# A change to a kernel

A Trainium2 kernel in raw Bass. Each change is traced through the code before it is run; then its result is given, and at the end why.

## The kernel

This version passes the check below. Parts that the changes do not touch are left out, as marked.

~~~python
from contextlib import ExitStack
import concourse.bass as bass
from concourse import mybir
F32 = mybir.dt.float32
F16 = mybir.dt.float16
BF16 = mybir.dt.bfloat16
I32 = mybir.dt.int32
I16 = mybir.dt.int16
ALU = mybir.AluOpType
ACT = mybir.ActivationFunctionType
AX = mybir.AxisListType
ENGINE = mybir.EngineType
P = 128
D = 128
HEADS = 8
CH = D // HEADS
ROW = HEADS * (CH + 1)
# ... lines 18 to 29 left out
class Shapes:
    def __init__(self, n_nodes, n_edges):
        self.n = n_nodes
        self.nb = -(-n_nodes // P)
        self.last = n_nodes - (self.nb - 1) * P
# ... lines 35 to 38 left out
        assert self.tiles % 2 == 0
# ... lines 40 to 43 left out
        assert self.cut <= 512 and self.nc <= 16384 and self.nb * self.w <= SLOT
# ... lines 45 to 47 left out
        assert self.csteps <= 2048
        self.strides = -(-self.csteps // STRIDE)
        self.groups = -(-(self.pairs + self.nb - 1) // 2)
        self.padded = -(-self.groups // 16) * 16
    def rows(self, b):
        return P if b < self.nb - 1 else self.last
# ... lines 54 to 56 left out
    def up(self, step=1):
        self.n += step
        return self.sem, step
    def at(self, value):
        return self.base + value
class Net:
    def __init__(self, nc, ctx, s, io, out):
        self.nc, self.ctx, self.s, self.io, self.out = nc, ctx, s, io, out
        self.psum = ctx.enter_context(nc.psum_tensor("psum", [P, 8, 512], F32))
# ... lines 66 to 69 left out
    def sb(self, scope, name, shape, dt=F32, side="left"):
        self.names += 1
        return scope.enter_context(self.nc.sbuf_tensor(f"{name}_{self.names}", shape, dt, side=side))
    def dram(self, name, shape, dt=F32):
        return self.nc.dram_tensor(name, shape, dt, kind="Internal").ap()
    def flag(self, name, gathers=False):
        if self.free[gathers]:
            sem, base = self.free[gathers].pop()
        else:
            self.names += 1
            sem, base = self.ctx.enter_context(self.nc.semaphore(f"{name}_{self.names}")), 0
        self.held.append((gathers, Signal(sem, base)))
        return self.held[-1][1]
    def stage_over(self):
        for gathers, x in self.held:
            self.free[gathers].append((x.sem, x.base + x.n))
# ... lines 86 to 88 left out
    def values(self, engine, row, lo, hi, top):
        _, values = self.nc.values_load_multi_w_load_instructions(
            row[:, lo:hi], engines=[engine], min_val=0, max_val=top,
            skip_runtime_bounds_check_because="the tables are clamped to this range on the chip")
        return list(values)
class Registers:
    def __init__(self, k, engine, row, n, top, at_once=8):
        self.k, self.engine, self.row, self.n, self.top, self.at_once = k, engine, row, n, top, at_once
        self.ready = {}
        self.fill(0)
    def fill(self, i):
        if i < self.n:
            hi = min(self.n, i + self.at_once)
            self.ready.update(zip(range(i, hi), self.k.values(self.engine, self.row, i, hi, self.top)))
    def at(self, i):
        if i % self.at_once == 0:
            self.fill(i + self.at_once)
        return self.ready.pop(i)
    def take(self, i):
        self.fill(i + self.at_once)
        return [self.ready.pop(j) for j in range(i, min(i + self.at_once, self.n))]
class Path:
    def __init__(self, k, scope, name, last, every, src_table, dst_table, shift, windows, nsteps):
        self.k, self.last, self.every, self.src_table, self.dst_table = k, last, every, src_table, dst_table
        self.shift, self.windows = shift, windows
        self.tiles, self.width = last.shape[0] // every, src_table.shape[1]
# ... lines 115 to 129 left out
    def sync(self, e):
        io = self.k.io
        e.dma_start(self.win[:, :, :].rearrange("p t v -> p (t v)"), self.last.partition_broadcast(P)).then_inc(*self.loaded.up(16))
        e.dma_start(self.tile_no[:, :], io["c_tile_no"][0:self.tiles].partition_broadcast(P)).then_inc(*self.loaded.up(16))
# ... lines 134 to 158 left out
    def gpsimd(self, e):
        for c in range(self.nch):
            e.wait_ge(self.indexed.sem, self.indexed.at(c + 1))
            for to, table in ((self.src, self.src_table), (self.dst, self.dst_table)):
                e.indirect_dma_start(
                    to[:, c, :], None, table, bass.IndirectOffsetOnAxis(ap=self.index[:, c:c + 1], axis=0)).then_inc(*self.fetched.up(16))
class CountTables:
# ... lines 166 to 177 left out
    def stage(self, scope):
        k, s, n = self.k, self.k.s, self.k.s.csteps
        self.kb = -(-s.tiles // P)
        self.last = s.tiles - (self.kb - 1) * P
        self.cuts = [(lo, min(n, lo + 397)) for lo in range(0, n, 397)]
# ... lines 183 to 193 left out
        self.before = sb("before", [P, kb, n], F16)
# ... lines 195 to 198 left out
        self.fill, self.early = sb("c_fill", [1, s.strides], I32), sb("c_early", [1, s.strides])
# ... lines 200 to 208 left out
    def sync(self, e):
        io, kb, last, tiles = self.k.io, self.kb, self.last, self.k.s.tiles
        full = (kb - 1) * P
        e.dma_start(self.tile_no[:, :], io["c_tile_no"].partition_broadcast(P)).then_inc(*self.numbers_here.up(16))
        e.dma_start(self.step[:, :], io["c_step"]).then_inc(*self.numbers_here.up(16))
        e.wait_ge(self.blank.sem, self.blank.at(2))
        for rows, of, here in ((self.dst, io["dst_rows"], self.dst_here), (self.src, io["src_rows"], self.src_here)):
            for j in range(2):
                e.dma_start(rows[:, j, 0:kb - 1, :],
                                    of[j:j + full, :].rearrange("(b p) e -> p b e", p=P)).then_inc(*here.up(16))
                e.dma_start(rows[0:last, j, kb - 1, :], of[j + full:j + tiles, :]).then_inc(*here.up(16))
        e.dma_start(self.iota[:, :], io["c_iota"].partition_broadcast(P)).then_inc(*self.tables_here.up(16))
        e.dma_start(self.far[:, :], io["c_far"].partition_broadcast(P)).then_inc(*self.tables_here.up(16))
    def vector(self, e):
# ... lines 223 to 234 left out
        assert s.w == 5
# ... lines 236 to 256 left out
        for j, (what, op) in enumerate(((P - 1, ALU.bitwise_and), (7, ALU.logical_shift_right))):
# ... lines 258 to 269 left out
        for to, of in ((self.lows, self.iota), (self.keys, self.far)):
            e.tensor_copy(to[:, :, :], of[:, :].rearrange("p (n o) -> p n o", o=1)
                               .to_broadcast([P, of.shape[1], 2])).then_inc(*v.up())
        for c, (lo, hi) in enumerate(self.cuts):
# ... lines 274 to 289 left out
        e.wait_ge(self.emptied.sem, self.emptied.at(len(self.cuts)))
        self.places(e)
    def places(self, e):
        s, v = self.k.s, self.v
        assert STRIDE * PAIRS == 32 and SLOT == 128
# ... lines 295 to 298 left out
        e.tensor_scalar(self.fill[:, :], self.window[:, ::STRIDE], 3, None, ALU.logical_shift_right).then_inc(*v.up())
# ... lines 300 to 303 left out
        for to, more in ((self.clear, 1), (self.pair, PAIRS - 1)):
            e.tensor_scalar(to[:, :], self.fill[:, :], float(more), None, ALU.add).then_inc(*v.up())
        e.tensor_scalar(self.early[:, :], self.fill[:, :], 1.0, float(wide * (s.fills - 1)),
# ... lines 307 to 311 left out
        e.scalar_tensor_tensor(self.early[:, :], self.fill[:, :], float(wide), self.early[:, :],
# ... lines 313 to 319 left out
    def tensor(self, e):
# ... lines 321 to 323 left out
        for c, (lo, hi) in enumerate(self.cuts):
# ... lines 325 to 328 left out
            for q, parts in ((0, (0,)), (1, (1,)), (2, (2, 3)), (3, ())):
# ... lines 330 to 332 left out
                for i, (b, rows) in enumerate(terms):
                    deep = P if b < kb - 1 else self.last
                    last = e.matmul(bank[at + q][0:rows.shape[1], 0:few], rows[0:deep, :],
                                    self.before[0:deep, b, lo:hi], start=i == 0, stop=i == len(terms) - 1)
                last.then_inc(*self.summed.up())
        e.wait_ge(self.emptied.sem, self.emptied.at(len(self.cuts)))
        e.wait_ge(self.lows_kept.sem, self.lows_kept.at(len(self.cuts)))
    def scalar(self, e):
        for c, (lo, hi) in enumerate(self.cuts):
            e.wait_ge(self.summed.sem, self.summed.at(4 * c + 1))
            e.activation(self.low[:, lo:hi], self.k.bank[4 * (c % 2)][:, 0:hi - lo], ACT.Copy).then_inc(*self.lows_kept.up())
def tables(k, c):
# ... lines 345 to 349 left out
    with ExitStack() as scope:
# ... lines 351 to 353 left out
        groups = Path(k, scope, "e", io["dst_last"], 2, src_pairs, dst_pairs, 7, s.nb, 2 * s.padded)
        en = groups.nch
# ... lines 356 to 359 left out
        k.e_new = [k.dram(x, (s.padded, 2 * wide), BF16) for x in ("e_new_before", "e_new_behind")]
# ... lines 361 to 366 left out
        e_first = sb("first", [P, en])
# ... lines 368 to 375 left out
        rel_rows, *new_rows = (x.rearrange("g (k e) -> (g k) e", k=2) for x in (k.e_rel_rows, *k.e_new))
# ... lines 377 to 388 left out
        turns.append((rowf[:, :], pair[:, :, :].rearrange("p a c -> p (a c)")))
        early = len(turns)
        turns.append((rows3[:, :], trio[:, :, :].rearrange("p a c -> p (a c)")))
# ... lines 392 to 398 left out
        with k.nc.Block() as block:
            @block.vector
            def _(e):
                e.memset(k.eps[:, :], EPS).then_inc(*v.up())
                groups.vector(e, v)
                c.vector(e)
                e.memset(guard[:, :], -5.0).then_inc(*ends_ready.up())
                e.tensor_scalar(e_first[:, :], groups.window[:, :], float(P), None, ALU.mult).then_inc(*v.up())
                e.wait_ge(groups.fetched.sem, groups.fetched.at(32 * en))
                e.tensor_copy(e_dst[:, :, :], groups.dst[:, :, :]).then_inc(*v.up())
                t = v.n
                e.wait_ge(v.sem, v.at(t))
                e.tensor_copy(srcf[:, :, :], groups.src[:, :, :]).then_inc(*v.up())
# ... lines 412 to 414 left out
                e.tensor_copy(pair[:, 0, :], groups.tile[:, :]).then_inc(*v.up())
                e.tensor_copy(pair[:, 1, :], groups.window[:, :]).then_inc(*v.up())
# ... lines 417 to 421 left out
                for j, at in enumerate((0, wide - 1)):
                    e.scalar_tensor_tensor(ends[:, j, :], groups.window[:, :], 1024.0, key[:, :, at],
# ... lines 424 to 435 left out
                for j, at in enumerate((0, wide - 1)):
# ... lines 437 to 443 left out
            def _(e):
                c.tensor(e)
                e.wait_ge(ident_here.sem, ident_here.at(16))
                for i, (_, what) in enumerate(turns):
# ... lines 448 to 457 left out
            def _(e):
                c.gpsimd(e)
                groups.gpsimd(e)
# ... lines 461 to 464 left out
            def _(e):
                groups.sync(e)
# ... lines 467 to 492 left out
def count_matrix(k, c, counts, room):
# ... lines 494 to 498 left out
    with ExitStack() as scope:
# ... lines 500 to 507 left out
        with k.nc.Block() as block:
            @block.vector
            def _(e):
                e.memset(none[:, :], 0.0).then_inc(*consts.up())
                for q in range(chunks):
# ... lines 513 to 515 left out
                    for to, table, of in ((lows, c.lows, c.low), (keys, c.keys, c.key)):
                        wide_of = to.shape[3]
                        of_step = of[:, lo:lo + few].rearrange("p (n o i) -> p n o i", o=1, i=2)
                        every = table[:, :, :].rearrange("p (o v) i -> p o v i", o=1)
                        e.tensor_tensor(
                            to[:, q % ring, 0:few // 2, :, :], every.to_broadcast([P, few // 2, wide_of, 2]),
                            of_step.to_broadcast([P, few // 2, wide_of, 2]), ALU.is_equal).then_inc(*hots.up())
            @block.tensor
            def _(e):
# ... lines 525 to 529 left out
                for i in range(BANKS):
                    e.matmul(k.bank[i], none[:, 0:P], none[:, :], start=True, stop=True, skip_group_check=True)
                    last = clear(k.bank[i][:, 511:512])
                last.then_inc(*cleared.up())
                for j in range(s.strides):
# ... lines 535 to 540 left out
                    two = k.psum[:, bass.ds(2 * ahead, 2), :]
                    for i in range(2):
                        clear(two[:, i, 511:512])
                    if j % per == 0:
                        e.wait_ge(hots.sem, hots.at(2 * (j // per) + 2))
                    for i in range(j * STRIDE, min(s.csteps, (j + 1) * STRIDE)):
# ... lines 547 to 549 left out
                        last = e.matmul(flat[:, bass.ds(at, cols)], lows[hot], keys[hot], start=False, stop=True,
                                        skip_group_check=True)
                    last.then_inc(*counted.up())
            @block.scalar
            def _(e):
# ... lines 555 to 572 left out
                for fill in range(s.fills - 2, s.fills):
                    e.wait_ge(copied.sem, copied.at(copied.n))
                    pair = 2 * (fill % PAIRS)
                    few = min(STRIDE, s.windows - fill * STRIDE)
                    read_out(k.psum[:, pair:pair + 2, :],
                                       slice(fill * wide, fill * wide + few * w), few).then_inc(*copied.up())
# ... lines 579 to 614 left out
def load_nodes(k, e, to, loaded):
    s, full = k.s, (k.s.nb - 1) * P
    e.dma_start(to[:, 0:s.nb - 1, :], k.io["x"][0:full, :].rearrange("(b l) f -> l b f", l=P)).then_inc(*loaded.up(16))
    e.dma_start(to[0:s.last, s.nb - 1, :], k.io["x"][full:s.n, :]).then_inc(*loaded.up(16))
def layer0_sums(k, x_out, nodes, ht, counts):
# ... lines 620 to 624 left out
    with ExitStack() as scope:
# ... lines 626 to 638 left out
        with k.nc.Block() as block:
            @block.sync
            def _(e):
                e.wait_ge(padded.sem, padded.at(1))
                load_nodes(k, e, nodes, loaded)
                for to, what in ((w_msg[:, 0:D], io["L0_gnn_W_msg"]), (w_msg[:, D:D + 1], io["L0_gnn_W_att"][0:D, :]),
                                 (w_dst[:, :], io["L0_gnn_W_att"][D:2 * D, :]),
                                 (b_msg[:, :], io["L0_gnn_b_msg"].partition_broadcast(P)),
                                 (b_att[:, :], io["L0_gnn_b_att"].partition_broadcast(P))):
                    e.dma_start(to, what).then_inc(*loaded.up(16))
            @block.vector
            def _(e):
# ... lines 651 to 661 left out
                for n in range(s.nb * parts):
                    i, c = divmod(n, parts)
# ... lines 664 to 670 left out
            def _(e):
# ... lines 672 to 679 left out
                for n in range(s.nb * parts):
                    i, c = divmod(n, parts)
# ... lines 682 to 686 left out
            def _(e):
# ... lines 688 to 700 left out
                for c in range(8):
                    e.matmul(k.bank[c][:, 0:cut], w_dst[:, 0:1].to_broadcast([P, P]),
                                       ht[:, c * cut:(c + 1) * cut], start=True, stop=True).then_inc(*spread.up())
                e.wait_ge(kept.sem, kept.at(8))
                for n in range(s.nb * parts):
                    i, c = divmod(n, parts)
# ... lines 707 to 712 left out
def layer0_gates(k, x_out, nodes, ht):
    s, io, cut = k.s, k.io, k.s.cut
    agg = x_out[:, :, :].rearrange("p b f -> p (b f)")[:, 0:s.nc]
    new = nodes[:, :, :].rearrange("p b f -> p (b f)")
    with ExitStack() as scope:
# ... lines 718 to 727 left out
        with k.nc.Block() as block:
            @block.sync
            def _(e):
                for to, what in ((w_ih[:, :], io["L0_gnn_W_ih_t"]), (w_hh[:, :], io["L0_gnn_W_hh_t"]),
                                 (cols[:, 0:3], io["L0_gnn_b_ih_t"]), (cols[:, 3:6], io["L0_gnn_b_hh_t"]),
                                 (cols[:, 6:7], k.column("L0_gnn_gamma")), (cols[:, 7:8], k.column("L0_gnn_beta"))):
                    e.dma_start(to, what).then_inc(*loaded.up(16))
# ... lines 735 to 748 left out
            def _(e):
# ... lines 750 to 763 left out
                for c in range(8):
                    cs = slice(c * cut, (c + 1) * cut)
                    e.activation(new[:, cs], new[:, cs], ACT.Identity, bias=mv[:, 3:4], scale=mv[:, 2:3]).then_inc(*scaled.up())
            @block.vector
            def _(e):
                e.wait_ge(loaded.sem, loaded.at(16 * 6))
                e.tensor_tensor(bias[:, :], cols[:, 0:2], cols[:, 3:5], ALU.add).then_inc(*v.up())
                for c in range(8):
# ... lines 772 to 786 left out
                    e.tensor_tensor(new[:, cs], r, m, ALU.add).then_inc(*v.up())
# ... lines 788 to 790 left out
                    e.bn_stats(stats[:, c, :], new[:, c * cut:c * cut + real]).then_inc(*mixed.up())
# ... lines 792 to 862 left out
def hop(k, e, counts, halves, hopped, freed, first):
    s = k.s
    for b in range(s.nb):
        rows, q = s.rows(b), first + b
# ... lines 867 to 869 left out
        for i in range(s.nb):
            last = e.matmul(ps, counts[:, i, b * P:b * P + rows], halves[:, i, :], start=i == 0, stop=i == s.nb - 1)
        last.then_inc(*hopped.up())
def layer1(k, x, rdeg, counts):
    s = k.s
    share = -(-s.quads // s.nb)
    cuts = [(c, c * share, min((c + 1) * share, s.quads)) for c in range(s.nb) if c * share < s.quads]
    by_row = k.io["edge_t"].rearrange("i r e -> r i e")
    with ExitStack() as scope:
# ... lines 879 to 881 left out
        with ExitStack() as inner:
            rows = k.sb(inner, "hs", [P, s.nb, D])
            first = Halves(k, inner, x, halves[0], rows)
            v = k.flag("halves_vector")
            with k.nc.Block() as block:
# ... lines 887 to 890 left out
                def _(e):
                    first.scalar(e)
                @block.vector
                def _(e):
                    first.vector(e, v)
# ... lines 896 to 901 left out
        high, low, added = k.flag("high"), k.flag("low"), k.flag("added")
        part_here, part_summed = [k.flag("part_here") for _ in range(2)], k.flag("part_summed")
        with k.nc.Block() as block:
            @block.sync
            def _(e):
                for c, lo, hi in cuts:
# ... lines 908 to 917 left out
            def _(e):
                for n in range(3):
                    out = halves[(n + 1) % 2]
                    for b in range(s.nb):
# ... lines 922 to 925 left out
                        if q >= 4:
                            if n < 2 or b < 4:
                                e.wait_ge(low.sem, low.at(q - 3))
                            else:
                                e.wait_ge(added.sem, added.at(b - 3))
                        e.activation(tmp[0:r, q % 4, 0, :], k.bank[q % 8][0:r, D:2 * D], ACT.Copy,
                                              scale=rdeg[0:r, b:b + 1]).then_inc(*lower.up())
                        if n == 1 and b < len(cuts):
                            c, lo, hi = cuts[b]
# ... lines 935 to 941 left out
            def _(e):
                for n in range(3):
                    out = halves[(n + 1) % 2]
                    for b in range(s.nb):
# ... lines 946 to 961 left out
                        else:
                            e.tensor_tensor(x[0:r, b, :], x[0:r, b, :], t1, ALU.add).then_inc(*added.up())
                e.wait_ge(part_summed.sem, part_summed.at(len(cuts)))
                e.tensor_reduce(k.edge_sum[:, :], sums[:, 0:len(cuts)], AX.X, ALU.add).then_inc(*v.up())
        k.stage_over()
def layer2(k, x, rdeg, counts):
    s, io, cut = k.s, k.io, k.s.cut
    with ExitStack() as scope:
# ... lines 970 to 974 left out
        with ExitStack() as inner:
            halves = k.sb(inner, "halves", [P, s.nb, 2 * D + 1], F16)
            rows_of = mt[:, :].rearrange("p (b f) -> p b f", f=D)
            h = Halves(k, inner, x, halves, rows_of)
# ... lines 979 to 981 left out
            with k.nc.Block() as block:
                @block.sync
                def _(e):
                    for j, name in enumerate(names):
# ... lines 986 to 1017 left out
                def _(e):
                    for b in range(s.nb):
# ... lines 1020 to 1022 left out
                        e.transpose(k.bank[b % 8][:, 0:P], rows_of[:, b, :], k.ident[:, :]).then_inc(*turned.up())
# ... lines 1024 to 1031 left out
            with k.nc.Block() as block:
                @block.tensor
                def _(e):
                    for b in range(s.nb):
# ... lines 1036 to 1039 left out
                        for i in range(s.nb):
                            last = e.matmul(ps, counts[:, i, b * P:b * P + r], halves[:, i, :],
                                            start=i == 0, stop=i == s.nb - 1)
                        last.then_inc(*hopped.up())
# ... lines 1044 to 1076 left out
        with k.nc.Block() as block:
            @block.sync
            def _(e):
                for j, name in enumerate(("W1", "W2", "W_self")):
# ... lines 1081 to 1115 left out
def rows_of(row, blocks):
    return row[:, :].rearrange("p (o f) -> p o f", o=1).to_broadcast([P, blocks, row.shape[1]])
# ... lines 1118 to 1138 left out
def project(k, x, h, xr, own, w_e):
# ... lines 1140 to 1142 left out
    with ExitStack() as scope:
# ... lines 1144 to 1147 left out
        att, some, mean = sb("att_rows", [P, D]), sb("att_some", [P, 3, D]), sb("mean", [P, ROW])
# ... lines 1149 to 1156 left out
        with k.nc.Block() as block:
            @block.sync
            def _(e):
                for j in range(4):
                    e.dma_start(raw[j * DE:(j + 1) * DE, 2, :], io["L3_gnn_W_e"]).then_inc(*loaded.up(16))
                for to, what in ((att[:, :], io["att_row"].partition_broadcast(P)),
                                 (raw[:, 0, :], io["L3_gnn_W_l"]), (raw[:, 1, :], io["L3_gnn_W_r"]),
                                 (cols[:, 0:1], k.column("L3_gnn_ln1_g")), (cols[:, 1:2], k.column("L3_gnn_ln1_b"))):
                    e.dma_start(to, what).then_inc(*loaded.up(16))
                for lo in range(0, s.nb, part):
                    hi = min(lo + part, s.nb)
                    full = min(hi, s.nb - 1)
                    e.wait_ge(kept.sem, kept.at(2 * hi))
                    e.dma_start(k.xl[lo * P:full * P, :].rearrange("(b l) f -> l b f", l=P),
                                          xl[:, lo:full, :]).then_inc(*stored.up(16))
                    if hi == s.nb:
                        e.dma_start(k.xl[full * P:s.n, :], xl[0:s.last, full, :]).then_inc(*stored.up(16))
# ... lines 1174 to 1181 left out
            def _(e):
                e.wait_ge(widened.sem, widened.at(3))
                e.matmul(k.bank[7][:, 0:ROW], k.edge_sum[:, 0:1].to_broadcast([P, P]), flat[2],
# ... lines 1185 to 1194 left out
            def _(e):
# ... lines 1196 to 1199 left out
                e.scalar_tensor_tensor(some[:, :, :], raw[:, :, :], NEG_SLOPE, rows_of(att, 3), ALU.mult, ALU.mult).then_inc(*v.up())
                t = v.n
                e.wait_ge(v.sem, v.at(t))
                e.tensor_reduce(w[:, :, :, CH], some[:, :, :].rearrange("p j (h c) -> p j h c", c=CH),
# ... lines 1204 to 1215 left out
                for b in range(s.nb):
# ... lines 1217 to 1228 left out
                    e.tensor_tensor(zs, zs, rows_of(mean, few), ALU.add).then_inc(*v.up())
                    t = v.n
                    heads = zs.rearrange("p b (h c) -> p b h c", c=CH + 1)
                    e.wait_ge(v.sem, v.at(t))
                    e.scalar_tensor_tensor(heads[:, :, :, 0:CH], heads[:, :, :, 0:CH], 0.0,
                                                    att_of(k, few), ALU.max, ALU.mult).then_inc(*v.up())
                    t = v.n
                    e.wait_ge(v.sem, v.at(t))
                    e.tensor_reduce(own[:, lo:b + 1, :], heads, AX.X, ALU.add).then_inc(*v.up())
        k.stage_over()
def att_of(k, rows):
    return k.att[:, :, 0:CH].rearrange("p (o h) c -> p o h c", o=1).to_broadcast([P, rows, HEADS, CH])
class Batch:
    def __init__(self, i, first, n):
# ... lines 1243 to 1276 stand in the diff
        return 2 * (u + 1) + sum(b.first <= u for b in plan)
    def new_rows(b):
        return 16 * 2 * sum(a.n for a in plan if a.two == b.two and a.i <= b.i)
    with ExitStack() as scope:
        def sb(name, shape, dt=F32):
            return k.sb(scope, name, shape, dt)
        src, regs = sb("src", [P, 4 * s.padded], I32), sb("regs", [1, 2, steps], I32)
        place, iota = sb("place", [P, 16]), sb("iota", [P, P])
        rel, minus_rel = sb("rel", [P, 4 * s.padded]), sb("minus_rel", [P, 4 * s.padded])
        rows, edges = sb("rows", [P, ring, 4 * ROW]), sb("edges", [P, slots, P])
        rel_row, hot = sb("rel_row", [P, slots, 4 * P], I16), sb("hot", [P, 2, 4 * P])
        z, alpha = sb("z", [P, 2, 4 * ROW]), sb("alpha", [P, 2, 4, 16, HEADS])
        new, trial, last = sb("new", [P, 2, 2, 4 * P], BF16), sb("trial", [P, 2, 4 * P]), sb("last", [P, 4 * P])
# ... lines 1290 to 1298 left out
        apart = sb("apart", [P, 2, 4, P])
        rows2 = sb("rows2", [P, 2, D])
        v, s_own = k.flag("attention_vector"), k.flag("attention_scalar")
        loaded, ready, own_here = k.flag("attention_loaded"), k.flag("attention_ready"), k.flag("own_rows_here")
        got = [k.flag("rows_got", True) for _ in range(slots)]
        edge_here, rel_here = ([k.flag(q) for _ in range(slots)] for q in ("edges_here", "rel_here"))
        new_here = [k.flag("new_here") for _ in range(2)]
        hots, products, sums, leaky, alphas = (k.flag(q) for q in ("hots", "logit_products", "sums", "leaky", "alphas"))
        turned, trials, lines_here, lines_kept, chained = (k.flag(q) for q in (
            "alpha_turned", "trials", "lines_here", "lines_kept", "chained"))
        carries_here, carried, tops, less, exps = (k.flag(q) for q in (
            "carries_here", "carried", "tops", "alpha_less", "alpha_exp"))
# ... lines 1311 to 1317 stand in the diff
        def pair_of(g):
            return k.psum[:, 2 * (g % 2):2 * (g % 2) + 2, 0:2 * ROW]
        def rows_at(g):
            return rows[:, g % ring, :]
        def weight_of(u, lo, hi):
            b = batch_of(u)
            return weight[:, b.two, :, u - b.first, lo:hi]
        with k.nc.Block() as block:
            @block.sync
            def _(e):
                for to, what in ((src[:, :], k.e_src), (place[:, :], io["c_step"]), (rel[:, :], k.e_rel),
                                 (regs[:, :, :], k.e_regs[:, 0:steps].rearrange("(o a) n -> o a n", o=1)),
                                 (iota[:, :], io["c_iota"].partition_broadcast(P)),
                                 (by_pair[:, :, :, :], k.e_rows[0:2, 0:steps].rearrange("(o a) (n v) -> o a n v", o=1, v=2)),
                                 (firsts[:, :, :].rearrange("p n v -> p (n v)"), k.e_rows[2, 0:steps].partition_broadcast(HEADS)),
                                 (rows2[:, 0, :], io["L3_gnn_bias"].partition_broadcast(P)),
                                 (rows2[:, 1, :], io["L3_gnn_b2"].partition_broadcast(P))):
                    e.dma_start(to, what).then_inc(*loaded.up(16))
                e.wait_ge(loaded.sem, loaded.at(here))
                pair = Registers(k, ENGINE.SP, regs[0:1, 0, :], 2 * groups, s.pairs)
                pairs_t = io["edge_t"].rearrange("q (v r) e -> (q v) r e", v=2)
                def fetch(g):
                    r, old = g % slots, g - slots
                    two = pair.at(2 * g), pair.at(2 * g + 1)
                    if old >= 0:
                        e.wait_ge(products.sem, products.at(old + 1))
                    for j, at in enumerate(two):
                        e.dma_start(edges[j * P // 2:(j + 1) * P // 2, r, :], pairs_t[bass.ds(at, 1), :, :]
                                                    .rearrange("o r e -> (o r) e")).then_inc(*edge_here[r].up(16))
                    if old >= 0:
                        e.wait_ge(hots.sem, hots.at(old + 1))
                    e.dma_start(rel_row[:, r, :], k.e_rel_rows[g, :].partition_broadcast(P)).then_inc(*rel_here[r].up(16))
                for g in range(groups):
                    if g in begun:
                        b = begun[g]
                        if b.i >= 2:
                            e.wait_ge(less.sem, less.at(3 * (b.i - 1)))
                        for j in range(2):
                            for c in range(b.n):
                                at = slice(HEADS * c, HEADS * (c + 1))
                                e.dma_start(
                                    new[at, b.two, j, :], k.e_new[j][g + c, :].partition_broadcast(HEADS)).then_inc(*new_here[b.two].up(16))
                    fetch(g)
                e.wait_ge(products.sem, products.at(groups))
                e.dma_start(xr[:, 0:s.nb - 1, :], k.xl[0:full, :].rearrange("(b l) f -> l b f", l=P)).then_inc(*own_here.up(16))
                e.dma_start(xr[0:s.last, s.nb - 1, :], k.xl[full:s.n, :]).then_inc(*own_here.up(16))
                e.wait_ge(own_here.sem, own_here.at(32))
            @block.gpsimd
            def _(e):
                e.wait_ge(loaded.sem, loaded.at(here))
                for g in range(groups):
                    r = g % slots
                    if g >= slots:
                        e.wait_ge(sums.sem, sums.at(g - slots + 1))
                    if g >= ring:
                        e.wait_ge(weighted.sem, weighted.at(g - ring + 1))
                    for j in range(4):
                        at = 4 * g + j
# ... lines 1376 to 1383 stand in the diff
                    r, two, pair = g % slots, g % 2, pair_of(g)
                    node_rows = [xr[:, bass.ds(block_of.at(2 * g + j), 1), :].rearrange("p o f -> p (o f)") for j in range(2)]
                    e.wait_ge(hots.sem, hots.at(g + 1))
                    e.wait_ge(edge_here[r].sem, edge_here[r].at(2 * lap(g)))
                    if g >= 2:
                        e.wait_ge(sums.sem, sums.at(g - 1))
                    for j in range(4):
                        if j % 2 == 0:
                            e.matmul(pair[:, j // 2, :], edges[:, r, :], w_e[:, j:j + 2, :].rearrange("p j f -> p (j f)"),
                                     start=True, stop=False)
                        final = e.matmul(pair[:, j // 2, j % 2 * ROW:(j % 2 + 1) * ROW], hot[:, two, j * P:(j + 1) * P],
                                         node_rows[j // 2], start=False, stop=j % 2 == 1)
                    final.then_inc(*products.up())
                def turn_alpha(b):
                    e.wait_ge(alphas.sem, alphas.at(b.over))
                    if b.i:
                        e.wait_ge(weights.sem, weights.at(2 * b.i))
                    for j in range(4):
                        e.transpose(turn_bank[0:b.lines, j * P:(j + 1) * P], alpha[:, b.two, j, 0:b.n, :]
                                              .rearrange("p c h -> p (c h)"), k.ident[:, :]).then_inc(*turned.up())
                def turn_ends(b):
                    for j, at in enumerate((4 * P - 1, 0)):
# ... lines 1406 to 1413 left out
                def turn_weights(b):
# ... lines 1415 to 1419 left out
                    for j in range(4):
                        e.transpose(misc[:, j * P:j * P + b.lines], last[0:b.lines, j * P:(j + 1) * P],
                                            k.ident[0:b.lines, 0:b.lines]).then_inc(*back.up())
                def sum_rows(u):
                    at, bank = u % deep, k.bank[6 + u % 2]
                    if u >= 2:
                        e.wait_ge(added.sem, added.at(adds(u - 2)))
                    if u in begun:
                        i = begun[u].i
                        e.wait_ge(spread.sem, spread.at(3 * i + 3))
                        e.matmul(bank[:, 2 * wide:2 * wide + scaled], is_first[:, :], factor[:, :], start=True, stop=False)
                        e.matmul(bank[:, 2 * wide:2 * wide + scaled], others[:, :], ones[:, :],
                                            start=False, stop=True).then_inc(*factors.up())
                    e.wait_ge(hot_scalar.sem, hot_scalar.at(u + 1))
                    if vector_hots(u):
                        e.wait_ge(hot_vector.sem, hot_vector.at(vector_hots(u)))
                    e.wait_ge(filled.sem, filled.at(u + 1))
                    e.wait_ge(weighted.sem, weighted.at(u + 1))
                    for j in range(4):
                        to = bank[:, j // 2 * wide:(j // 2 + 1) * wide]
                        final = e.matmul(to, near_hot[:, at, j, :], both[:, at, j, :], start=j % 2 == 0, stop=j % 2 == 1)
                    final.then_inc(*totals.up())
# ... lines 1442 to 1456 stand in the diff
                    if b.i:
                        e.wait_ge(chained.sem, chained.at(4 * b.i))
                    for j in range(2):
                        to, mark = line[:, j, :, 1:b.n + 1], fresh[:, j, :, 1:b.n + 1]
                        if j:
                            to, mark = to[:, :, ::-1], mark[:, :, ::-1]
                        e.activation(mark, begins[:, j:j + 1, b.first:b.over].to_broadcast([1, HEADS, b.n]),
                                                   ACT.Copy).then_inc(*lines_kept.up())
                        e.wait_ge(lines_here.sem, lines_here.at(2 * b.i + 2))
                        e.activation(to, misc[0:1, j * P:j * P + b.lines]
                                                   .rearrange("p (c h) -> p h c", h=HEADS), ACT.Copy).then_inc(*lines_kept.up())
                def exponentials(b):
# ... lines 1469 to 1471 left out
                    e.activation(fall[:, b.two, 2:3], fall[:, b.two, 1:2], ACT.Exp).then_inc(*exps.up())
                def keep_weights(b):
                    if b.i >= 2:
                        e.wait_ge(weighted.sem, weighted.at(plan[b.i - 2].over))
                        e.wait_ge(filled.sem, filled.at(plan[b.i - 2].over))
                    for j, bank in enumerate((turn_bank, misc)):
                        e.wait_ge(back.sem, back.at(8 * b.i + 4 * j + 4))
                        e.activation(
                            weight[:, b.two, :, 0:b.n, j * HEADS:(j + 1) * HEADS],
                            bank[:, :].rearrange("p (k c h) -> p k c h", k=4, h=HEADS)[:, :, 0:b.n, :], ACT.Copy).then_inc(*weights.up())
                def fill(u):
                    at, mine = u % deep, scalar_hots(u)
                    if u >= deep:
                        e.wait_ge(totals.sem, totals.at(u - deep + 1))
                    e.wait_ge(weights.sem, weights.at(2 * batch_of(u).i + 2))
                    e.activation(both[:, at, :, D:], weight_of(u, 0, 2 * HEADS), ACT.Copy).then_inc(*filled.up())
                    if u >= 2:
                        e.wait_ge(hot_scalar.sem, hot_scalar.at(u - 1))
                    for j in range(mine):
                        e.activation(apart[:, u % 2, j, :], iota[:, :], ACT.Abs,
                                            bias=minus_rel[:, 4 * u + j:4 * u + j + 1]).then_inc(*far.up())
                    e.wait_ge(far.sem, far.at(far.n))
                    e.activation(near_hot[:, at, 0:mine, :], apart[:, u % 2, 0:mine, :], ACT.Relu,
# ... lines 1495 to 1509 stand in the diff
            @block.vector
            def _(e):
                e.memset(acc[:, :, :], 0.0).then_inc(*v.up())
                e.memset(ones[:, :], 1.0).then_inc(*v.up())
                e.memset(line[:, :, :, 0], NONE).then_inc(*v.up())
                e.memset(fresh[:, :, :, 0], NONE).then_inc(*v.up())
                e.wait_ge(loaded.sem, loaded.at(here))
                e.tensor_reduce(begins[:, :, :], by_pair[:, :, :, :], AX.X, ALU.min).then_inc(*v.up())
                t = v.n
                e.wait_ge(v.sem, v.at(t))
                e.tensor_scalar(minus_rel[:, :], rel[:, :], -1.0, None, ALU.mult).then_inc(*ready.up())
                heads = k.ident[0:HEADS, 0:HEADS]
                e.tensor_copy(mask[:, 0:D].rearrange("p (h c) -> p h c", c=CH),
                                   heads.rearrange("p (h o) -> p h o", o=1).to_broadcast([HEADS, HEADS, CH])).then_inc(*v.up())
                e.tensor_copy(mask[:, D:], heads).then_inc(*v.up())
                e.wait_ge(v.sem, v.at(v.n))
                block_of = Registers(k, ENGINE.DVE, regs[0:1, 1, :], 2 * groups, s.nb - 1)
                def one_hots(g):
                    e.wait_ge(rel_here[g % slots].sem, rel_here[g % slots].at(lap(g)))
                    if g >= 2:
                        e.wait_ge(products.sem, products.at(g - 1))
                    e.tensor_scalar(hot[:, g % 2, :], rel_row[:, g % slots, :], place[:, 0:1], None, ALU.is_equal).then_inc(*hots.up())
                def add_rows(g):
                    e.wait_ge(products.sem, products.at(g + 1))
                    e.wait_ge(got[g % slots].sem, got[g % slots].at(4 * lap(g)))
# ... lines 1535 to 1542 left out
                def head_sums(g):
# ... lines 1544 to 1547 left out
                    e.tensor_reduce(alpha[:, b.two, :, g - b.first, :], z[:, g % 2, :].rearrange(
                        "p (v h c) -> p v h c", v=4, h=HEADS), AX.X, ALU.add).then_inc(*alphas.up())
                def scan(b, j, initial):
                    to, at, what = trial[0:b.lines, j, :], new[0:b.lines, b.two, j, :], turn_bank[0:b.lines, :]
                    if j:
                        to, at, what = to[:, ::-1], at[:, ::-1], what[:, ::-1]
                    return e.tensor_tensor_scan(to, at, what, initial, ALU.add, ALU.max)
                def scan_alone(b):
                    e.wait_ge(turned.sem, turned.at(4 * b.i + 4))
                    e.wait_ge(new_here[b.two].sem, new_here[b.two].at(new_rows(b)))
# ... lines 1558 to 1582 left out
                def below_top(b):
# ... lines 1584 to 1588 left out
                    e.tensor_tensor(fall[:, b.two, 0:1], carry[0:HEADS, 0:1], trial[0:HEADS, 0, 0:1], ALU.subtract).then_inc(*v.up())
                    t = v.n
                    e.scalar_tensor_tensor(last[0:b.lines, :], new[0:b.lines, b.two, 1, :], 0.0, top,
                                                   ALU.is_lt, ALU.mult).then_inc(*less.up())
                    e.wait_ge(v.sem, v.at(t))
                    e.scalar_tensor_tensor(fall[:, b.two, 1:2], new[0:HEADS, b.two, 0, 0:1], 0.0,
                                                   fall[:, b.two, 0:1], ALU.is_equal, ALU.mult).then_inc(*less.up())
                def spread_fall(b):
                    if b.i:
                        e.wait_ge(factors.sem, factors.at(b.i))
                    node = firsts[:, b.first, 0:1]
                    e.tensor_scalar(is_first[:, :], iota[0:HEADS, :], node, None, ALU.is_equal).then_inc(*spread.up())
                    e.tensor_scalar(others[:, :], iota[0:1, :], node[0:1, :], None, ALU.not_equal).then_inc(*spread.up())
                    e.wait_ge(exps.sem, exps.at(2 * b.i + 2))
                    e.tensor_scalar(factor[:, :], mask[:, :], fall[:, b.two, 2:3], None, ALU.mult).then_inc(*spread.up())
                def weigh(u):
                    at, b = u % deep, batch_of(u)
                    if u >= deep:
                        e.wait_ge(totals.sem, totals.at(u - deep + 1))
# ... lines 1608 to 1611 left out
                    e.tensor_tensor(
                        both[:, at, :, 0:D].rearrange("p v (h c) -> p v h c", c=CH),
                        rows_at(u).rearrange("p (v h c) -> p v h c", v=4, h=HEADS)[:, :, :, 0:CH],
                        weight_of(u, 0, HEADS).rearrange("p v (h o) -> p v h o", o=1).to_broadcast([P, 4, HEADS, CH]),
                        ALU.mult).then_inc(*weighted.up())
                def add(u):
                    bank = k.bank[6 + u % 2]
                    blocks = [acc[:, bass.ds(block_of.at(2 * u + j), 1), :].rearrange("p o f -> p (o f)") for j in range(2)]
                    e.wait_ge(totals.sem, totals.at(u + 1))
                    if u in begun:
                        to = blocks[0][:, 0:scaled]
                        if u:
                            e.wait_ge(added.sem, added.at(adds(u - 1)))
                        e.wait_ge(factors.sem, factors.at(begun[u].i + 1))
                        e.tensor_tensor(to, to, bank[:, 2 * wide:2 * wide + scaled], ALU.mult).then_inc(*added.up())
# ... lines 1627 to 1650 stand in the diff
                            part(b)
        k.stage_over()
def feed_forward(k, x, h, acc, xr, own):
    s, io = k.s, k.io
    wide = 400
    assert wide * 8 == s.nb * P
    full = (s.nb - 1) * P
    with ExitStack() as scope:
        def sb(name, shape, dt=F32):
            return k.sb(scope, name, shape, dt)
        w1, w2, cols = sb("w1", [P, 2 * D]), sb("w2f", [P, 2, D]), sb("cols4", [P, 4])
        den, mid = sb("den", [P, s.nb, HEADS]), sb("mid4", [P, 2, s.nb * P])
# ... lines 1663 to 1670 left out
        def per_head(m):
            return m.rearrange("p b (h o) -> p b h o", o=1).to_broadcast([P, s.nb, HEADS, CH])
# ... lines 1673 to 1675 left out
        with k.nc.Block() as block:
            @block.sync
            def _(e):
                for to, what in ((w1[:, :], io["L3_gnn_W1"]),
# ... lines 1680 to 1682 left out
                    e.dma_start(to, what).then_inc(*loaded.up(16))
                e.wait_ge(done.sem, done.at(s.nb))
                e.dma_start(k.out[0:full, :].rearrange("(b l) f -> l b f", l=P), x[:, 0:s.nb - 1, :]).then_inc(*output.up(16))
                e.dma_start(k.out[full:s.n, :], x[0:s.last, s.nb - 1, :]).then_inc(*output.up(16))
# ... lines 1687 to 1734 left out
            def _(e):
# ... lines 1736 to 1739 left out
                for i in range(16):
                    c, j = divmod(i, 2)
# ... lines 1742 to 1745 left out
            def _(e):
                affine.tensor(e)
                e.wait_ge(loaded.sem, loaded.at(16 * 5))
                for i in range(16):
                    c, j = divmod(i, 2)
# ... lines 1751 to 1791 left out
def layouts(inputs):
# ... lines 1793 to 1798 left out
    dst = np.concatenate([dst, np.full(room, s.pad_dst, dst.dtype)])
# ... lines 1800 to 1819 left out
def kernel(**inputs):
# ... lines 1821 to 1825 left out
    io = {name: nc.dram_tensor(name, a.shape, mybir.dt.from_np(a.dtype), kind="ExternalInput").ap()
# ... lines 1827 to 1831 left out
~~~

## The check

Each version is built for the chip and then run in the instruction-level simulator with its race detector on. The run must end, and the outputs must be finite and agree with the reference within bounds. A version can fail by a data race, a semaphore race, a deadlock, NaN or inf, wrong values, a read of memory that it has not written, or a refusal by the build. The simulator fills memory that was never written with NaN and refuses most reads of bytes that still belong to an earlier tile.

## Change 1, to the kernel above

~~~diff
--- before.py
+++ after.py
@@ -1243,34 +1243,47 @@
         self.i, self.first, self.n = i, first, n
         self.over, self.two, self.lines = first + n, i % 2, n * HEADS
 def batches(groups):
-    full, rest = divmod(groups, 16)
-    sizes = [16] * full
-    if rest:
-        last = (16 + rest) // 3
-        sizes = sizes[:-1] + [16 + rest - last, last]
-        if sizes[-2] > 16:
-            sizes[-2:] = [16, rest]
+    full = (groups - 16) // 16
+    rest = groups - 16 * full - 12
+    assert 6 <= rest <= 16
+    sizes = [16] * full + [rest, 6, 6]
     found, first = [], 0
     for i, n in enumerate(sizes):
         found.append(Batch(i, first, n))
         first += n
     return found
+def schedule(plan, groups, lag, late):
+    slots, u = [], 0
+    while u < groups:
+        t, due = len(slots), []
+        while u < groups and len(due) < (2 if t >= late else 1) and t >= lag:
+            if next(b for b in plan if b.first <= u < b.over).over + 6 > t:
+                break
+            due.append(u)
+            u += 1
+        slots.append(due)
+    return slots
 def attention(k, x, h, xr, w_e, acc):
     s, io, groups = k.s, k.io, k.s.groups
     steps = 2 * s.padded
     ring, slots, ahead, deep, lag = 28, 6, 4, 4, 22
     wide = D + 2 * HEADS
     scaled = D + HEADS
+    cuts = s.nb // 5
+    assert s.nb % 5 == 0
     here = 16 * 9
     full = (s.nb - 1) * P
     plan = batches(groups)
+    due = schedule(plan, groups, lag, groups - 32)
+    due.append([])
+    slot_of = {u: t for t, some in enumerate(due) for u in some}
     begun = {b.first: b for b in plan}
     def batch_at(t, piece):
         return next((b for b in plan if b.over + piece == t), None)
     def batch_of(g):
         return next(b for b in plan if b.first <= g < b.over)
     def scalar_hots(u):
-        return 4 if u < groups - lag - 2 else 2
+        return 4 if slot_of[u] < groups - 2 else 2
     def vector_hots(u):
         return sum(4 - scalar_hots(i) for i in range(u + 1))
     def adds(u):
@@ -1311,7 +1324,7 @@
         back, weights = k.flag("turned_back"), k.flag("weights")
         spread, factors, filled, weighted = (k.flag(q) for q in ("spread", "factors", "filled", "weighted"))
         far, hot_scalar, hot_vector = k.flag("apart"), k.flag("hot_by_scalar"), k.flag("hot_by_vector")
-        totals, added, biased = k.flag("totals"), k.flag("added"), k.flag("biased")
+        totals, added = k.flag("totals"), k.flag("added")
         turn_bank, misc = k.bank[4], k.bank[5]
         def lap(g):
             return 16 * (g // slots + 1)
@@ -1376,8 +1389,6 @@
                         e.indirect_dma_start(
                             rows[:, g % ring, j * ROW:(j + 1) * ROW], None, k.xl,
                             bass.IndirectOffsetOnAxis(ap=src[:, at:at + 1], axis=0)).then_inc(*got[r].up(16))
-                e.tensor_tensor(h[:, :, :], h[:, :, :], rows2[:, 0:1, :].to_broadcast([P, s.nb, D]), ALU.add).then_inc(*biased.up())
-                e.tensor_tensor(x[:, :, :], x[:, :, :], rows2[:, 1:2, :].to_broadcast([P, s.nb, D]), ALU.add).then_inc(*biased.up())
             @block.tensor
             def _(e):
                 def logits(g):
@@ -1442,15 +1453,15 @@
                 e.wait_ge(loaded.sem, loaded.at(here))
                 block_of = Registers(k, ENGINE.PE, regs[0:1, 1, :], 2 * groups, s.nb - 1)
                 logits(0)
-                for t in range(groups + lag):
+                for t in range(len(due)):
                     if t + 1 < groups:
                         logits(t + 1)
                     for piece, turn in ((0, turn_alpha), (1, turn_ends), (2, turn_carries), (5, turn_weights)):
                         b = batch_at(t, piece)
                         if b:
                             turn(b)
-                    if t >= lag:
-                        sum_rows(t - lag)
+                    for u in due[t]:
+                        sum_rows(u)
             @block.scalar
             def _(e):
                 def keep_ends(b):
@@ -1495,15 +1506,15 @@
                                                bias=1.0, scale=-1.0).then_inc(*hot_scalar.up())
                 e.wait_ge(loaded.sem, loaded.at(here))
                 e.wait_ge(ready.sem, ready.at(1))
-                for t in range(groups + lag):
+                for t in range(len(due)):
                     b = batch_at(t, 1)
                     if b:
                         keep_ends(b)
                     b = batch_at(t, 5)
                     if b:
                         keep_weights(b)
-                    if 0 <= t + 1 - lag < groups:
-                        fill(t + 1 - lag)
+                    for u in (due[t + 1] if t + 1 < len(due) else []):
+                        fill(u)
                     b = batch_at(t, 4)
                     if b:
                         exponentials(b)
@@ -1627,24 +1638,29 @@
                     for j, to in enumerate(blocks):
                         e.wait_ge(added.sem, added.at(adds(u) - 2 + j))
                         e.tensor_tensor(to, to, bank[:, j * wide:(j + 1) * wide], ALU.add).then_inc(*added.up())
+                def add_bias(i):
+                    c, second = divmod(i, 2)
+                    to = (x if second else h)[:, 5 * c:5 * c + 5, :]
+                    e.tensor_tensor(to, to, rows_of(rows2[:, second, :], 5), ALU.add).then_inc(*v.up())
                 one_hots(0)
                 one_hots(1)
-                for t in range(groups + lag + 1):
-                    u = t - lag
+                for t in range(len(due)):
                     if t + 2 < groups:
                         one_hots(t + 2)
                     if t < groups:
                         add_rows(t)
-                    if u in begun:
-                        spread_fall(begun[u])
-                    if 0 <= u < groups:
+                    for u in due[t]:
+                        if u in begun:
+                            spread_fall(begun[u])
                         weigh(u)
                     if t < groups:
                         bend(t)
-                    if u >= 1:
-                        add(u - 1)
+                    for u in due[t - 1] if t else []:
+                        add(u)
                     if t < groups:
                         head_sums(t)
+                    if t < 2 * cuts:
+                        add_bias(t)
                     for piece, part in ((0, scan_alone), (2, scan_ends), (3, scan_all), (4, below_top)):
                         b = batch_at(t, piece)
                         if b:
~~~

### Trace

1. The diff, in order.
 - `batches`: sizes become `[16] * full + [rest, 6, 6]`, with an assert on `rest`.
 - `schedule`: new host-side list of which groups `u` are summed in slot `t`, at most two per slot from `late`.
 - `attention` head: `cuts`, `due`, `slot_of`; `scalar_hots` uses `slot_of[u]`.
 - Flags: `biased` is dropped.
 - gpsimd: both bias adds on `h` and `x` are removed.
 - tensor: the loop runs over `len(due)` and calls `sum_rows(u)` for `due[t]`.
 - scalar: `fill(u)` for `due[t + 1]`.
 - vector: `spread_fall`/`weigh` for `due[t]`, `add` for `due[t - 1]`, and new `add_bias(t)` on `h`, `x`, `rows2`, with `v`.

2. Batch sizes. `full = (groups - 16) // 16`; with r = (groups - 16) mod 16, `rest` = r + 4, so the assert admits r from 2 to 12. The group count comes from left-out shape lines. The sizes sum to 16·full + rest + 12 = groups. Example: groups = 102 gives full = 5, r = 6, rest = 10, sizes 16×5, 10, 6, 6. `over` is then 16, 32, 48, 64, 80, 90, 96, 102. The largest `lines` is 128, which fits the partitions.

3. The schedule, same example, late = 70. Slot 22 gives u = 0, since 16 + 6 = 22. Until slot 69 one per slot, u = t - 22, up to u = 47. Batch 3 (48..63) needs t ≥ 70, so slots 70..77 take two each. Batch 4 (64..79) needs t ≥ 86, giving slots 86..93. Batch 5 needs 96: slots 96..100. Batch 6 needs 102: slots 102..104. Batch 7 needs 108: slots 108..110. An empty slot is appended, so the last `add` runs in slot 111. Each u appears once and in ascending order, as `Registers.at` requires.

4. Does the 28-deep `rows` ring starve? gpsimd for g waits for `weighted.at(g - ring + 1)`, that is weigh(g - 28). The worst delay of weigh(u) is slot u + 22: u = 64 runs in slot 86, u = 80 in slot 96. Therefore weigh(g - 28) is issued by slot g - 6, well before add_rows(g) in slot g. The ring leaves slack.

5. Two sums in one slot. Slot 70 on the vector engine: spread_fall(batch 3), weigh(48), weigh(49), then add for slot 69. `weigh(49)` waits for totals at 49 - 4 + 1 = 46, meaning sum_rows(45), from slot 67. On tensor, sum_rows(49) waits for `added` of adds(47), and add(47) comes after the two weighs on vector. Add(47) waits for totals of 47 from slot 69. For slot 71, weigh(51) needs totals of 47: present. Sum_rows(50) waits for add(48), issued in vector slot 71 after weigh(50) and weigh(51), which do not need totals of 50. No cycle.

6. Bias adds. nb·128 = 3200 gives nb = 25, so cuts = 5 and `add_bias` runs for t = 0..9, covering blocks 5c..5c+4 of `h` and `x` once each. `rows_of(rows2[:, second, :], 5)` broadcasts [P, 128] to [P, 5, 128]. `rows2` is loaded under `loaded`, and the vector engine waits for `loaded.at(here)` with here = 16·9 for nine transfers. The ten targets are disjoint, so neighbouring adds share no bytes. The removed gpsimd lines carried no wait. This part is closed.

7. Who frees `new` and lets sync proceed? In sync: `if g in begun:` then `if b.i >= 2: e.wait_ge(less.sem, less.at(3 * (b.i - 1)))`, and only after that and the `new` loads `fetch(g)`. The `less` increments stand in `below_top`, run by vector at slot `b.over + 4`. Two are printed and one would be in left-out lines 1584 to 1588; 3·(i - 1) is the count after batches 0..i-2. So fetch(b.first) needs below_top of batch i-2 to be complete.

8. What does vector need from that fetch? At the top of slot t: `if t + 2 < groups: one_hots(t + 2)`, whose first line waits on `rel_here[g % slots]` at lap(g). The only increment to that lap is the last DMA of fetch(g). Question: is below_top(i-2) always ahead of one_hots(first of i)? It needs over(i-2) + 4 < first(i) - 2, because the pieces run at the end of a slot and `one_hots` at its head. Since first(i) = over(i-2) + size(i-1), this requires size(i-1) > 6.

9. Test by size. With size 16: batch 2 has first 32, one_hots(32) sits in slot 30 and below_top(batch 0) in slot 20. That closes. Batch 6 (first 90): previous size 10, below_top(batch 4) in slot 84, one_hots(90) in slot 88. That closes too. In the old plan the last batch followed one of 16 + rest - (16 + rest)//3 or 16, at least 11, so it always had room.

10. Last batch, i = 7, first = 96, previous size 6. Sync at g = 96 waits for less.at(18): all of batches 0..5. below_top(batch 5) is due at slot 90 + 4 = 94. Vector in slot 94 starts with one_hots(96), since 96 < 102. It waits for `rel_here[0]` at 16·17 = 272. That value comes from fetch(96), which sync has not issued, as it stands at the `less` wait. `less` holds 15 there, from batches 0..4. Vector cannot reach below_top(batch 5), later in the same slot and in the same in-order stream.

11. Can anything else raise either semaphore? No other printed engine increments `less` or `rel_here`. The Trainium skill's DMA page puts a DMA's semaphore wait on the issuing sequencer before dispatch, so sync cannot slip fetch(96) past it. Earlier rel rows do not help: the preceding use of slot 0 is g = 90, at 256. In general terms one_hots(groups - 6) and below_top of the `rest` batch both fall in slot groups - 8, whatever the value of `rest`. With rest = 6 the cycle already closes one batch earlier.

12. Other engines: tensor then stalls in logits(96) on `hots`, and scalar and gpsimd stall behind. None feeds sync or vector a way out.

13. Weighing. The doubled sums, the ring and the bias adds hold up. The two six-group batches leave sync waiting for `less` while vector waits for the row that sync would fetch. This does not depend on timing; only the third `less` increment per batch is unseen, and the count 3·(i - 1) implies it. The forecast is a hang near the end of the attention loop.

Verdict before the run: it deadlocks (chance of passing: 5 in 100).

### Result

The version deadlocked.

~~~text
DeadlockException: Deadlock detected!
simulate(): machine quiescent with 7 timeline(s) still parked — deadlock:
  Core 0: DVE waits for SP, SP waits for DVE.
  Core 0: DVE is stuck at I-51088 (EventSemaphore, just before kernel.py:1542): c_dst_here_76 (Sem115) is 946 and must be >= 962. SP I-30664 (DMACopy, kernel.py:1362) would add 16, but comes 17 instructions after I-30631, where SP is stuck.
  Core 0: SP is stuck at I-30631 (DMACopy, kernel.py:1371): alpha_less_203 (Sem138) is 36 and must be >= 39. DVE I-51136 (TensorTensor, kernel.py:1599) would add 1, but comes 18 instructions after I-51088, where DVE is stuck; 10 more instructions would add to it.
  Core 0: ACT is stuck at I-43342 (Activation, kernel.py:1481): alpha_less_203 (Sem138) is 36 and must be >= 37. SP I-51863 (DMACopy, kernel.py:1701) would add 16, but comes 54 instructions after I-30631, where SP is stuck; 10 more instructions would add to it.
  Core 0: PL is stuck at I-33672 (EventSemaphore, just before kernel.py:1389): e_indexed_21 (Sem101) is 210 and must be >= 211. DVE I-51093 (TensorTensor, kernel.py:1548) would add 1, but comes 3 instructions after I-51088, where DVE is stuck; 7 more instructions would add to it.
  Core 0: PE is stuck at I-40838 (EventSemaphore, just before kernel.py:1403): ident_here_42 (Sem104) is 224 and must be >= 225. DVE I-51089 (TensorScalarPtr, kernel.py:1542) would add 1, but comes 1 instruction after I-51088, where DVE is stuck; 5 more instructions would add to it.
~~~

## Trying a fix

Step 10 found it: DVE lacks 946 to 962 on `rel_here`, SP lacks 36 to 39 on `less`, the three increments of the `rest` batch's `below_top`. The repair can let `fetch(g)` go ahead of that wait, which guards only `new`; swapping them keeps the batch sizes and schedule.

~~~diff
--- before.py
+++ after.py
@@ -1362,4 +1362,5 @@
                     e.dma_start(rel_row[:, r, :], k.e_rel_rows[g, :].partition_broadcast(P)).then_inc(*rel_here[r].up(16))
                 for g in range(groups):
+                    fetch(g)
                     if g in begun:
                         b = begun[g]
@@ -1371,5 +1372,4 @@
                                 e.dma_start(
                                     new[at, b.two, j, :], k.e_new[j][g + c, :].partition_broadcast(HEADS)).then_inc(*new_here[b.two].up(16))
-                    fetch(g)
                 e.wait_ge(products.sem, products.at(groups))
                 e.dma_start(xr[:, 0:s.nb - 1, :], k.xl[0:full, :].rearrange("(b l) f -> l b f", l=P)).then_inc(*own_here.up(16))
~~~

The last batch's first row is now fetched before sync waits on `less`, so vector passes `one_hots` and reaches `below_top` in that slot. The next fetch is needed one slot later. The `new` loads keep their guard and counts, and `scan_alone` wants them only at `b.over`. No buffer or semaphore is added. The risk left is a second fault in the doubled tail, whose waits in left-out lines cannot be checked. Chance of passing: 83 in 100.

The patched version passed the check.

The run confirms the swap in the simulator; the patched version was not run on a chip. It cures the fault: the first row of each batch no longer stands behind `less`, and the guard on `new` stays. The `new` loads of a batch are now issued after that batch's first fetch instead of before it. That `less` rises three times a batch rests on left-out lines and is likely. A second-last batch of more than six groups would also break the cycle, provided that `rest` is above six too.

## Why change 1 failed

A fetch that vector needs at the head of a slot must not stand behind a wait that vector satisfies only at the end of that slot or later. With sync's old order that held only if batch i-1 had more than 6 groups; the old plan kept the second-last batch at 12 or more. A chip would hang too: the cycle is in the code, and a DMA's semaphore wait sits on the issuing sequencer.

The trace in hindsight. The forecast was right. Steps 8, 10 and 11 decided it: the size-above-6 condition, the last batch failing it, and slot groups - 8 for both events. The example size was a stand-in; the message's 39 fits fifteen batches with base 0, with the same cycle. Step 7 rested on a third `less` increment in left-out lines; the gap from 36 to 39 agrees with three per batch. The result also bears out step 12: PE, ACT and Pool are parked on increments that DVE would make. The trace named no second fault, and the patched version met none in the check.

To carry over. When batch sizes shrink in a pipelined kernel, compare for each batch the slot in which one engine frees a buffer with the slot in which that engine first needs something the loader issues after its wait for that buffer; check the last, smallest batches by number.
